# A change to a kernel

A Trainium2 kernel in raw Bass. Each change is traced through the code before it is run; then its result is given, and at the end why.

## The inputs

From the reference program:

~~~python
kernel_name = 'mk_prb_d2_jaxref_r8_28e499'
~~~

The reference program's inputs, by name, type and shape:

~~~text
L0_attn_x: float32 [32, 256, 128]
L0_attn_rms_w: float32 [128]
L0_attn_in_proj: float32 [128, 512]
L0_attn_conv_w: float32 [256, 4]
L0_attn_conv_b: float32 [256]
L0_attn_x_proj: float32 [256, 40]
L0_attn_dt_w: float32 [8, 256]
L0_attn_dt_b: float32 [256]
L0_attn_A_log: float32 [256, 16]
L0_attn_D: float32 [256]
L0_attn_out_proj: float32 [256, 128]
L0_ffn_Wr: float32 [128, 8]
L0_ffn_br: float32 [8]
L0_ffn_W1: float32 [8, 128, 512]
L0_ffn_b1: float32 [8, 512]
L0_ffn_W2: float32 [8, 512, 128]
L0_ffn_b2: float32 [8, 128]
L1_attn_Wq_down: float32 [128, 1024]
L1_attn_Wk_down: float32 [128, 1024]
L1_attn_Wv_down: float32 [128, 1024]
L1_attn_Wq_up_c: float32 [64, 4]
L1_attn_Wq_up_e: float32 [64, 4]
L1_attn_Wk_up_c: float32 [64, 4]
L1_attn_Wk_up_e: float32 [64, 4]
L1_attn_Wv_up: float32 [64, 8]
L1_attn_Wc: float32 [128, 128]
L1_ffn_wg: float32 [128, 128]
L1_ffn_we: float32 [128, 128, 128]
~~~

## The kernel

This version passes the check below. Parts that the changes do not touch are left out, as marked.

~~~python
from contextlib import ExitStack
import numpy as np
import concourse.bass as bass
from concourse import mybir
F32 = mybir.dt.float32
BF16 = mybir.dt.bfloat16
ALU = mybir.AluOpType
ACT = mybir.ActivationFunctionType
AX = mybir.AxisListType
P = 128
NTOK = 32 * 256
NT = NTOK // P
D = 128
L = 256
EPS = 1e-5
T0 = 512
J0 = T0 // P
IT0 = NTOK // T0
HALF = 2
S = 16
RANK = 8
E0 = 8
FB = 4
TOP_P = 0.8
B_AT, DT_AT = 64, 96
class Signal:
    def __init__(self, sem, per):
        self.sem, self.per = sem, per
    def at(self, c, k):
        return c * self.per + (2 * self.per + k)
def layer0(nc, ctx, t, dram, b_d):
    def sb(name, shape, dt=F32):
        return ctx.enter_context(nc.sbuf_tensor(name, shape, dt))
    def signal(name, per):
        return Signal(ctx.enter_context(nc.semaphore(name)), per)
    def sem(name):
        return ctx.enter_context(nc.semaphore(name))
    XC, XT = 6, (NT - J0) // 6
# ... lines 39 to 43 left out
    A = sb("A", [P, HALF, S]); Dp = sb("Dp", [P, HALF]); outproj = sb("outproj", [P, HALF, D])
# ... lines 45 to 49 left out
    XN = sb("XN", [P, J0, D]); XR = sb("XR", [P, J0, D]); xrT = sb("xrT", [P, T0])
# ... lines 51 to 63 left out
    dA = ctx.enter_context(nc.psum_tensor("dA", [P, HALF, T0], F32))
    UP = [ctx.enter_context(nc.psum_tensor(f"UP{i}", [P, 512], F32)) for i in range(2)]
    DN = ctx.enter_context(nc.psum_tensor("DN", [P, 512], F32))
    Cp = [ctx.enter_context(nc.psum_tensor(f"Cp{i}", [P, 512], F32)) for i in range(2)]
    FRO = ctx.enter_context(nc.psum_tensor("FRO", [P, 512], F32))
    front = signal("front", 11)
# ... lines 70 to 81 left out
    xn_ready = signal("xn_ready", 4); dbx_ready = signal("dbx_ready", S); y_init = signal("y_init", 1)
# ... lines 83 to 114 left out
    WD, WDT = flat[:, 0:3 * HEADS * LAT].rearrange("p (n c) -> p n c", n=3), flat[:, 3 * HEADS * LAT:4 * HEADS * LAT]
    BD = H[:].rearrange("p a b c -> p (a b c)")[:, 0:3 * 4 * DH].rearrange("p (n r h d) -> p n r h d", n=3, r=2, h=2)
# ... lines 117 to 126 left out
    FIRST, OTHERS = slice(0, J0), slice(J0, NT)
    STATS_END = 2 * XC
    PROJ0 = 8
    def pipeline(fore, start, slot, end, eng, between=lambda s: None, finish=None):
        def stage_and_slot(s, it, par, first=False):
            if finish is None:
                slot(s, it, par, first=first)
                fore(s, it + 1, 1 - par)
            else:
                fore(s, it + 1, 1 - par)
                slot(s, it, par, first=first)
                finish(s, it, False)
# ... lines 139 to 155 left out
    def _(sp):
# ... lines 157 to 172 left out
        def load_b(k, it, par):
            src = b_d[par if k < S // 2 else 1 - par]
            if k == S // 2:
                sp.wait_ge(b_stored.sem, b_stored.at(it + 1, 16))
                sp.sem_inc(sp_paced, 1)
            sp.wait_ge(dbx_ready.sem, dbx_ready.at(it, 2 * k - 2))
            pair = 2 * k % S
            sp.dma_start(Bs[:, k % 2], src[pair:pair + 2, :].unsqueeze(0).to_broadcast([P, 2, T0])).then_inc(b_loaded[k % 2].sem, 16)
        def slot(s, it, par, first=False, final=False):
            if s % 2 == 1 and not (final and s + 3 >= S):
                load_b((s + 3) // 2, it, par)
        def fore(s, n, q):
            if s == 9:
                sp.wait_ge(dt_copied.sem, dt_copied.at(n, 1))
                sp.dma_start(b_d[q], dtB[B_AT:B_AT + S, :]).then_inc(b_stored.sem, 16)
        def start():
            load_b(S // 2, -1, 1)
            load_b(S // 2 + 1, -1, 1)
        pipeline(fore, start, slot, lambda it, par: None, sp)
    LOADED = 16 * len(loads)
    @block.tensor
    def _(pe):
# ... lines 195 to 212 left out
        def up(e, it, par, blocks):
            q = par if e < E0 else 1 - par
            if e == E0 and blocks[0] == 0:
                pe.wait_ge(xT_copied.sem, xT_copied.at(it + 1, 1))
            for f in blocks:
                k = e * FB + f
                pe.wait_ge(relu_done.sem, relu_done.at(it, k - 1))
                nc.tensor.matmul(UP[k % 2][:], W1[:, e % E0, f * P:(f + 1) * P], xnT[:, q, :], start=True, stop=True).then_inc(upf.sem, 1)
        def down(e, it, tiles):
            if tiles[0] == 0:
                pe.wait_ge(relu_done.sem, relu_done.at(it, (e + 1) * FB))
                pe.wait_ge(acc_done.sem, acc_done.at(it, e))
            for j in tiles:
                for f in range(FB):
                    last = nc.tensor.matmul(DN[:, j * P:(j + 1) * P], hT[:, e % 2, f, j * P:(j + 1) * P], W2[:, e, f, :],
                                            start=(f == 0), stop=(f == FB - 1))
            if tiles[-1] == J0 - 1:
                last.then_inc(downf.sem, 1)
        def output(it, par, tiles, last_one=False):
            if tiles[0] == 0:
                if not last_one:
                    pe.wait_ge(gT_copied.sem, gT_copied.at(it + 1, 1))
                pe.wait_ge(yz_done.sem, yz_done.at(it, 1))
            for j in tiles:
                nc.tensor.matmul(FRO[:, j * P:(j + 1) * P], gT[:, par, :], b2[:, j, :], start=True, stop=False)
                for h in range(HALF):
                    last = nc.tensor.matmul(FRO[:, j * P:(j + 1) * P], y[:, par, h, j * P:(j + 1) * P], outproj[:, h, :],
                                            start=False, stop=(h == 1))
            if tiles[-1] == J0 - 1:
                last.then_inc(outf.sem, 1)
        def make_c(s, it, par):
            q = par if s < S else 1 - par
            if s == S:
                pe.wait_ge(cc_done.sem, cc_done.at(it + 1, 1))
            pe.wait_ge(prod_done.sem, prod_done.at(it, s - 1))
            nc.tensor.matmul(Cp[s % 2][:], sel[:, s % S, :], CC[:, q, :], start=True, stop=True).then_inc(cready.sem, 1)
        def start():
            pe.wait_ge(wloaded, 16 * (len(wloads) + J0))
            up(E0, -1, 1, range(FB))
            make_c(S, -1, 1)
        def slot(s, it, par, first=False, final=False):
            more_up = not (final and s == S - 2)
            if s % 2 == 1:
# ... lines 256 to 266 left out
        def fore(s, n, q):
            if s == 2:
                pe.wait_ge(xn_ready.sem, xn_ready.at(n, 2))
                pe.wait_ge(gT_copied.sem, gT_copied.at(n - 1, 1))
                pe.wait_ge(x_done.sem, x_done.at(n - 2, 1))
# ... lines 272 to 274 left out
            elif s == 3:
                pe.wait_ge(xn_ready.sem, xn_ready.at(n, 3))
                pe.wait_ge(xT_copied.sem, xT_copied.at(n, 1))
                for j in range(J0):
# ... lines 279 to 313 left out
        def between(s):
            if PROJ0 <= s < PROJ0 + 6:
                project((s - PROJ0) // 2, (s - PROJ0) % 2)
        pipeline(fore, start, slot, lambda it, par: output(it, par, range(J0), last_one=True), pe, between)
    @block.scalar
    def _(act):
# ... lines 320 to 323 left out
        def roots(tiles, stat_step, root_done):
            act.wait_ge(stat_step, 7)
            nc.scalar.activation(stats[:, tiles, 0], q1[:, tiles], ACT.Sqrt).then_inc(root_done, 1)
            act.wait_ge(stat_step, 15)
            nc.scalar.activation(stats[:, tiles, 0], q2[:, tiles], ACT.Sqrt).then_inc(root_done, 1)
        roots(FIRST, stat_step, root_done)
        act.wait_ge(prep, 1)
        def project(n, part):
            if part == 0:
                act.wait_ge(wT, n + 1)
                nc.scalar.copy(WDT, dA[:].rearrange("p h t -> p (h t)")).then_inc(wTc, 1)
                return
            act.wait_ge(wE, n + 1)
            e = Cp[0][:, 0:256].rearrange("p (b r d) -> p b r d", r=2, d=2 * DH)
            if n == 2:
                nc.scalar.copy(wvg[:, 0:P].rearrange("p (b d) -> p b d", b=8), e[:, :, 0, :]).then_inc(wTc, 1)
            else:
                nc.scalar.copy(t["wq" if n == 0 else "wk"][:].rearrange("p (b d) -> p b d", b=8), e[:, :, 0, :])
                nc.scalar.copy(t["wqr" if n == 0 else "wkr"][:].rearrange("p (b d) -> p b d", b=8), e[:, :, 1, :]).then_inc(wTc, 1)
        def between(s):
            if PROJ0 <= s < PROJ0 + 6:
                project((s - PROJ0) // 2, (s - PROJ0) % 2)
            if s == STATS_END:
                roots(OTHERS, stat_step2, root_done2)
        def make_da(s, it, par):
            q = par if s < S else 1 - par
            if s == S:
                act.wait_ge(delta_done.sem, delta_done.at(it + 1, 1))
            act.wait_ge(scan_done.sem, scan_done.at(it, s))
            for h in range(HALF):
                nc.scalar.activation(dA[:, h, :].rearrange("p (b l) -> p b l", l=L)[:, :, 1:L],
                                     delta[:, q, h, :].rearrange("p (b l) -> p b l", l=L)[:, :, 1:L],
                                     ACT.Exp, scale=A[:, h, s % S:s % S + 1]).then_inc(da_ready.sem, 1)
        def relus(e, it, blocks):
            for f in blocks:
                k = e * FB + f
                act.wait_ge(upf.sem, upf.at(it, k + 1))
                if f == 0:
                    act.wait_ge(downf.sem, downf.at(it, e - 1))
                nc.scalar.activation(hT[:, e % 2, f, :], UP[k % 2][:], ACT.Relu, bias=b1[:, e % E0, f:f + 1]).then_inc(relu_done.sem, 1)
        def start():
            relus(E0, -1, range(FB))
            act.wait_ge(blanked, 1)
            make_da(S, -1, 1)
        def slot(s, it, par, first=False, final=False):
            if s % 2 == 0 and not (final and s == S - 2):
                relus(s // 2 + 1, it, range(0, 2))
            if not (final and s + 1 >= S):
                make_da(s + 1, it, par)
        def finish(s, it, final):
            if s % 2 == 0 and not (final and s == S - 2):
                relus(s // 2 + 1, it, range(2, FB))
        def delta_input(h, n):
            if h == 0:
                act.wait_ge(xi_done.sem, xi_done.at(n, 1))
            act.wait_ge(front.sem, front.at(n, 9 + h))
            nc.scalar.activation(umax[:, h, :], FRO[:], ACT.Relu, bias=dtb[:, h:h + 1])
            nc.scalar.activation(soft[:, h, :], FRO[:], ACT.Abs, bias=dtb[:, h:h + 1]).then_inc(u_done.sem, 1)
# ... lines 382 to 429 left out
    def _(pool):
# ... lines 431 to 437 left out
        def make_dbx(s, it, par):
            q = par if s < S else 1 - par
            if s == S:
                pool.wait_ge(dx_done.sem, dx_done.at(it + 1, 1))
            k = s // 2
            pool.wait_ge(b_loaded[k % 2].sem, b_loaded[k % 2].at(it, 16 * (k // 2 + 1)))
            pool.wait_ge(scan_done.sem, scan_done.at(it, s - 1))
            nc.gpsimd.tensor_tensor(dBx[:, s % 2], dx[:, q], Bs[:, k % 2, s % 2, :].unsqueeze(1).to_broadcast([P, HALF, T0]),
                                    ALU.mult).then_inc(dbx_ready.sem, 1)
        def slot(s, it, par, first=False, final=False):
            if not (final and s + 1 >= S):
                make_dbx(s + 1, it, par)
        def fore(s, n, q):
            def wide(v):
                return v[:, bass.ds(n * J0, J0)].unsqueeze(2).to_broadcast([P, J0, D])
            xs = X[:, bass.ds(n * J0, J0), :]
            if s == 0:
# ... lines 455 to 457 left out
                pool.sem_inc(paced, 1)
                nc.gpsimd.tensor_tensor(XR[:], xs, wide(mean), ALU.subtract).then_inc(xn_ready.sem, 1)
                pool.wait_ge(xn_ready.sem, xn_ready.at(n, 1))
                nc.gpsimd.tensor_tensor(XN[:], XR[:], wide(rstd), ALU.mult).then_inc(xn_ready.sem, 1)
            elif s == 1:
                pool.wait_ge(xn_ready.sem, xn_ready.at(n, 2))
                nc.gpsimd.tensor_tensor(XR[:], XN[:], wide(rrms), ALU.mult).then_inc(xn_ready.sem, 1)
            elif s == 2:
                pool.wait_ge(x_done.sem, x_done.at(n - 2, 1))
                pool.sem_inc(paced, 1)
                nc.gpsimd.tensor_tensor(FF[:, q], XN[:], xs, ALU.add).then_inc(xn_ready.sem, 1)
            elif s == 11:
                other = pr[:].unsqueeze(2).to_broadcast([P, J0, E0, E0])
# ... lines 471 to 490 left out
    def _(dve):
# ... lines 492 to 494 left out
        def norms(tiles, stat_step, root_done):
            token_stats(nc, dve, tiles, stats, mean, rstd, q1, q2, stat_step, root_done)
            r, b = rstd[:, tiles], q2[:, tiles]
            dve.wait_ge(stat_step, 12)
            nc.vector.tensor_tensor(b, b, r, ALU.mult).then_inc(stat_step, 1)
            dve.wait_ge(stat_step, 13)
            nc.vector.tensor_tensor(b, b, r, ALU.mult).then_inc(stat_step, 1)
            dve.wait_ge(stat_step, 14)
            nc.vector.tensor_scalar(b, b, EPS, None, ALU.add).then_inc(stat_step, 1)
            inverse_root(nc, dve, rrms[:, tiles], b, stats[:, tiles, 0], stat_step, root_done, 15, 2)
# ... lines 505 to 530 left out
        def add(s, it, par):
            if s == 0:
                dve.wait_ge(y_init.sem, y_init.at(it, 1))
            dve.wait_ge(prod_done.sem, prod_done.at(it, s + 1))
            dve.wait_ge(add_done.sem, add_done.at(it, s))
            nc.vector.tensor_tensor(y[:, par], y[:, par], H[:, s % 2], ALU.add).then_inc(add_done.sem, 1)
        def close(it, par):
            add(S - 1, it, par)
            dve.wait_ge(add_done.sem, add_done.at(it, S))
            nc.vector.tensor_tensor(y[:, par], y[:, par], zs[:, par], ALU.mult).then_inc(yz_done.sem, 1)
        def store(it, par):
            dve.wait_ge(outf.sem, outf.at(it, 1))
            dve.wait_ge(acc_done.sem, acc_done.at(it, E0))
            nc.vector.tensor_tensor(X[:, bass.ds(it * J0, J0), :], FRO[:].rearrange("p (j d) -> p j d", d=D), FF[:, par],
                                    ALU.add).then_inc(x_done.sem, 1)
        def restatistic(it):
            dve.wait_ge(x_done.sem, x_done.at(it, 1))
            for j in range(J0):
                last = nc.vector.bn_stats(stats[:, bass.ds(it * J0 + j, 1), :].rearrange("p o s -> p (o s)"),
                                          X[:, bass.ds(it * J0 + j, 1), :].rearrange("p o d -> p (o d)"))
            last.then_inc(restat.sem, 1)
        def accumulate(e, it, par):
            dve.wait_ge(downf.sem, downf.at(it, e + 1))
            dve.wait_ge(acc_done.sem, acc_done.at(it, e))
            if e == 0:
                dve.wait_ge(xn_ready.sem, xn_ready.at(it, 4))
            for j in range(J0):
                last = nc.vector.scalar_tensor_tensor(FF[:, par, j, :], DN[:, j * P:(j + 1) * P], gate[:, par, j, e:e + 1],
                                                      FF[:, par, j, :], ALU.mult, ALU.add)
            last.then_inc(acc_done.sem, 1)
        def slot(s, it, par, first=False, final=False):
            dve.wait_ge(da_ready.sem, da_ready.at(it, 2 * s + 2))
            dve.wait_ge(dbx_ready.sem, dbx_ready.at(it, s + 1))
# ... lines 564 to 580 left out
        def end(it, par):
            accumulate(E0 - 1, it, par)
            close(it, par)
            store(it, par)
            restatistic(it)
        def seqs(ap):
            return ap.rearrange("p (b l) -> p b l", l=L)
        def over(v, n=E0):
            return v.unsqueeze(2).to_broadcast([P, J0, n])
        def fore(s, n, q):
            def gstep(ins, k):
                ins.then_inc(gate_step.sem, 1)
                dve.wait_ge(gate_step.sem, gate_step.at(n, k))
# ... lines 594 to 619 left out
            elif s == 10:
                dve.wait_ge(hi_done.sem, hi_done.at(n, 1))
                nc.vector.scalar_tensor_tensor(rest[:], hi[:], split[0:3 * S, 0:1], FRO[0:3 * S, :], ALU.mult, ALU.add).then_inc(rest_done.sem, 1)
            elif s == 11:
                dve.wait_ge(mid_done.sem, mid_done.at(n, 1))
                dve.wait_ge(cready.sem, cready.at(n - 2, S))
                nc.vector.scalar_tensor_tensor(CC[:, q, :], mid[:], split[0:3 * S, 1:2], rest[:], ALU.mult, ALU.add).then_inc(cc_done.sem, 1)
                dve.wait_ge(gexp.sem, gexp.at(n, 1))
                gstep(nc.vector.tensor_reduce(g4[:, 1, :], pe_[:], AX.X, ALU.add), 4)
# ... lines 629 to 652 left out
NSEQ = NTOK // L
HEADS, LAT, DH = 16, 64, 8
GROUPS = 4
HG = HEADS // GROUPS
TERMS = ((0, 0), (0, 1), (0, 2), (1, 0), (1, 1), (2, 0))
KQ = len(TERMS) * DH
SCALE = 1.0 / float(np.sqrt(DH))
E1, CAP = 128, 32
NSLOT = E1 * CAP
# ... lines 662 to 678 left out
def inverse_root(nc, dve, out, v, root, stat_step, root_done, k, r):
    dve.wait_ge(root_done, r)
    nc.vector.reciprocal(out, root).then_inc(stat_step, 1)
    dve.wait_ge(stat_step, k + 1)
    nc.vector.tensor_tensor(root, out, out, ALU.mult).then_inc(stat_step, 1)
    dve.wait_ge(stat_step, k + 2)
    nc.vector.tensor_tensor(root, root, v, ALU.mult).then_inc(stat_step, 1)
    dve.wait_ge(stat_step, k + 3)
    nc.vector.tensor_scalar(root, root, -0.5, 1.5, ALU.mult, ALU.add).then_inc(stat_step, 1)
    dve.wait_ge(stat_step, k + 4)
    nc.vector.tensor_tensor(out, out, root, ALU.mult).then_inc(stat_step, 1)
def layer1(nc, ctx, t, dram, scratch):
    def sb(name, shape, dt=F32):
        return ctx.enter_context(nc.sbuf_tensor(name, shape, dt))
    def signal(name, per):
        return Signal(ctx.enter_context(nc.semaphore(name)), per)
    def sem(name):
        return ctx.enter_context(nc.semaphore(name))
# ... lines 697 to 705 left out
    XN = sb("XN2", [P, 2, J1, D]); XM = sb("XM2", [P, J1, D]); xnT = sb("xnT2", [P, L])
    t1 = sb("t1", [P, 2, L]); t2 = sb("t2", [P, 2, L]); QK = sb("QK", [P, 2, L]); R1 = sb("R1", [P, 2, L])
    SPL = sb("SPL", [P, 3, 2, L], BF16)
    QS = [sb(f"QS{i}", [64, HEADS, L], BF16) for i in range(2)]
    KS = [sb(f"KS{i}", [64, HEADS, L], BF16) for i in range(2)]
    V = [sb(f"V{i}", [P, J1, HEADS, DH + 1]) for i in range(2)]; VN = sb("VN", [P, 2, J1, HEADS, DH])
    PT = sb("PT", [P, 2, 1536])
    OSB = sb("OSB", [P, GROUPS, L]); rec = sb("rec", [P, HEADS]); YN = sb("YN", [P, J1, HEADS, DH]); yT = sb("yT", [P, L])
    NM = sb("NM", [P, J1, HEADS]); NR = sb("NR", [P, J1, HEADS]); NMS = sb("NMS", [P, J1, P // HEADS, HEADS], BF16)
    NMT = sb("NMT", [3 * HEADS, L], BF16)
    mx = sb("mx", [P, J1, 8]); ix = sb("ix", [P, J1, 8], mybir.dt.uint32); ef = sb("ef", [P, J1, 2])
    MK = sb("MK", [P, J1, 2, P], BF16); cs = sb("cs", [P, 2, P]); loc = sb("loc", [P, J1, 2])
    zeros = sb("zeros", [P, 2 * NTOK * D // (P * NSEQ)])
    SS = [ctx.enter_context(nc.psum_tensor(f"SS{i}", [P, 1536], F32)) for i in range(2)]
    FR = ctx.enter_context(nc.psum_tensor("FR", [P, 512], F32))
    OT = ctx.enter_context(nc.psum_tensor("OT", [P, 2, L], F32))
    FRb = FR[:].bitcast(BF16)
    fr_x = signal("fr_x", 1); fr_vg = signal("fr_vg", 1); fr_qk = signal("fr_qk", 1); fr_rot = signal("fr_rot", 1)
    fr_route = signal("fr_route", 2); fr_nm = signal("fr_nm", 1); fr_o = signal("fr_o", 2); fr_y = signal("fr_y", 1)
    fr_wc = signal("fr_wc", 1); p1 = signal("p1", GROUPS); p2 = signal("p2", GROUPS); pv = signal("pv", GROUPS)
    xT_done = signal("xT_done", 1); v_done = signal("v_done", 1); part_done = signal("part_done", 2)
    nm_copied = signal("nm_copied", 1); exp_done = signal("exp_done", GROUPS); ot_copied = signal("ot_copied", 2)
    yT_done = signal("yT_done", 1)
    top = signal("top", 4); rope = signal("rope", 2); route = signal("route", 13); max_done = signal("max_done", 8)
    nm_step = signal("nm_step", 4); epi = signal("epi", 4); x_upd = signal("x_upd", 1)
    xn_ready = signal("xn_ready1", 2); rest = signal("rest1", 3); v_placed = signal("v_placed", 1)
    xn_stored = signal("xn_stored", 16); parts_out = signal("parts_out", 16); parts_in = [signal(f"parts_in{i}", 16 * 12) for i in range(2)]
    nm_out = signal("nm_out", 16); nm_in = signal("nm_in", 16)
    loaded = sem("loaded1"); stat_step = sem("stat_step1"); root_done = sem("root_done1"); we_loaded = sem("we_loaded")
# ... lines 735 to 741 left out
    LOADED = 16 * len(loads)
    parts_d, nm_d, xn_d, y_d = scratch["parts"], scratch["nm"], scratch["xn"], scratch["y"]
    def schedule(eng, norm=None, front=None, split=None, pass1=None, maxima=None, pass2=None, values=None, epilogue=None):
        def do(piece, *args):
            if piece is not None:
                piece(*args)
        def step(c, par, normed=True, fronted=True, passed1=True, passed2=True, closed=True):
            other = 1 - par
            for g in range(GROUPS):
                if passed1:
                    do(pass1, g, c + 1, other)
                if g == 0:
                    if fronted:
                        do(front, 0, c + 2, par)
                    if closed:
                        do(values, GROUPS - 1, c - 1, other)
                    if fronted:
                        do(front, 1, c + 2, par)
                if g == 1 and fronted:
                    do(front, 3, c + 2, par)
                if g == 2 and closed:
                    do(epilogue, 2, c - 1, other)
                if g == 3 and fronted:
                    do(front, 5, c + 2, par)
                if passed2:
                    do(pass2, g, c, par)
                if g == 0 and fronted:
                    do(front, 2, c + 2, par)
                if g == 1 and fronted:
                    do(split, 0, c + 2, par)
                if g == 1 and closed:
                    do(epilogue, 0, c - 1, other)
                if g == 2:
                    if closed:
                        do(epilogue, 3, c - 1, other)
                    if normed:
                        do(norm, c + 3, other)
                if g == 3 and passed1:
                    do(maxima, c + 1, other)
                if passed2 and g:
                    do(values, g - 1, c, par)
                if g == 1:
                    if closed:
                        do(epilogue, 1, c - 1, other)
                    if fronted:
                        do(split, 1, c + 2, par)
                if g == 2 and fronted:
                    do(front, 4, c + 2, par)
        do(norm, 0, 0)
        step(-2, 0, passed1=False, passed2=False, closed=False)
        step(-1, 1, passed2=False, closed=False)
        step(0, 0, closed=False)
        with eng.Fori(0, NSEQ // 2 - 2) as i:
            for k in range(2):
                step(i * 2 + (1 + k), 1 - k)
        step(NSEQ - 3, 1, normed=False)
        step(NSEQ - 2, 0, normed=False, fronted=False)
        step(NSEQ - 1, 1, normed=False, fronted=False, passed1=False)
        step(NSEQ, 0, normed=False, fronted=False, passed1=False, passed2=False)
    @block.sync
    def _(sp):
        for dst, src in loads:
            sp.dma_start(dst, src, allow_slow_non_contiguous=True).then_inc(loaded, 16)
        sp.wait_ge(poolset, 2)
        sp.wait_ge(stat_step, 1)
        sp.sem_inc(xn_stored.sem, 32)
        sp.sem_inc(parts_out.sem, 32)
        for half in range(2):
            sp.sem_inc(parts_in[half].sem, 2 * 16 * 12)
        sp.sem_inc(nm_out.sem, 32)
        sp.sem_inc(nm_in.sem, 32)
        def norm(c, par):
            sp.wait_ge(xn_ready.sem, xn_ready.at(c, 2))
            sp.dma_start(xn_d.rearrange("(i p) d -> p i d", p=P)[:, bass.ds(c * J1, J1), :], XN[:, par]).then_inc(xn_stored.sem, 16)
            sp.dma_start(WE[:, bass.ds(c * (E1 // NSEQ), E1 // NSEQ), :],
                         dram["L1_ffn_we"].rearrange("e d f -> d e f")[:, bass.ds(c * (E1 // NSEQ), E1 // NSEQ), :]).then_inc(we_loaded, 16)
            sp.dma_start(y_d.rearrange("(p c r) d -> p c (r d)", p=P, c=NSEQ)[:, bass.ds(c, 1), :],
                         zeros[:].unsqueeze(1)).then_inc(yzero, 16)
        def load(half, c, par):
            sp.wait_ge(p2.sem, p2.at(c - 2, 2 * half + 2))
            heads = slice(half * HEADS // 2, (half + 1) * HEADS // 2)
            src = parts_d[par].rearrange("(h d) (r q t) -> d r q h t", d=DH, r=3, q=2)
            for n, term in enumerate(TERMS):
                for q, dst in enumerate((QS, KS)):
                    sp.dma_start(dst[par][DH * n:DH * n + DH, heads, :], src[:, term[q], q, heads, :]).then_inc(parts_in[half].sem, 16)
        def split(k, c, par):
            if k == 1:
                sp.wait_ge(rest.sem, rest.at(c, 3))
                for half in range(2):
                    sp.wait_ge(parts_in[half].sem, parts_in[half].at(c - 2, 16 * 12))
                sp.dma_start(parts_d[par], SPL[:].rearrange("p r q t -> p (r q t)")).then_inc(parts_out.sem, 16)
        def front(k, c, par):
            if k == 4:
                sp.wait_ge(parts_out.sem, parts_out.at(c, 16))
                load(0, c, par)
        def maxima(c, par):
            sp.wait_ge(nm_copied.sem, nm_copied.at(c, 1))
            sp.wait_ge(nm_in.sem, nm_in.at(c - 1, 16))
            sp.dma_start(nm_d[par], NMT[:]).then_inc(nm_out.sem, 16)
            sp.wait_ge(nm_out.sem, nm_out.at(c, 16))
            sp.dma_start(QS[par][KQ:KQ + 3, :, :], nm_d[par].rearrange("(r h) t -> r h t", r=3)).then_inc(nm_in.sem, 16)
        def pass1(g, c, par):
            if g == 0:
                load(1, c, par)
        schedule(sp, norm=norm, front=front, split=split, pass1=pass1, maxima=maxima)
        sp.wait_ge(xn_stored.sem, xn_stored.at(NSEQ - 1, 16))
        sp.wait_ge(nm_in.sem, nm_in.at(NSEQ - 1, 16))
        sp.wait_ge(we_loaded, 16 * NSEQ)
        sp.wait_ge(yzero, 16 * NSEQ)
    @block.tensor
    def _(pe):
        for s in (fr_x, fr_vg, fr_qk, fr_rot, fr_route, fr_nm, fr_o, fr_y, fr_wc, p1, p2, pv):
            pe.sem_inc(s.sem, 2 * s.per)
        pe.wait_ge(loaded, LOADED)
        pe.wait_ge(poolset, 2)
        pe.wait_ge(stat_step, 1)
        def front(k, c, par):
            if k == 0:
                pe.wait_ge(nm_copied.sem, nm_copied.at(c - 2, 1))
                pe.wait_ge(route.sem, route.at(c - 1, 10))
                pe.wait_ge(xn_ready.sem, xn_ready.at(c, 2))
                for j in range(J1):
                    last = nc.tensor.transpose(FR[:, j * P:(j + 1) * P], XN[:, par, j, :], ident[:])
                last.then_inc(fr_x.sem, 1)
            elif k == 1:
                pe.wait_ge(xT_done.sem, xT_done.at(c, 1))
                for j in range(J1):
                    last = nc.tensor.matmul(FR[:, 2 * j * P:2 * (j + 1) * P], xnT[:, j * P:(j + 1) * P], wvg[:], start=True, stop=True)
                last.then_inc(fr_vg.sem, 1)
            elif k == 2:
                pe.wait_ge(v_done.sem, v_done.at(c, 1))
                pe.wait_ge(top.sem, top.at(c, 4))
                for q, w in enumerate((wq, wk)):
                    last = nc.tensor.matmul(FR[:, q * L:(q + 1) * L], w[:], xnT[:], start=True, stop=True)
                last.then_inc(fr_qk.sem, 1)
            elif k == 3:
                pe.wait_ge(rope.sem, rope.at(c, 1))
                for q, w in enumerate((wqr, wkr)):
                    last = nc.tensor.matmul(FR[:, q * L:(q + 1) * L], w[:], xnT[:], start=True, stop=True)
                last.then_inc(fr_rot.sem, 1)
            else:
                j = k - 4
                if j == 0:
                    pe.wait_ge(rope.sem, rope.at(c, 2))
                    pe.wait_ge(x_upd.sem, x_upd.at(c - 3, 1))
                    pe.wait_ge(route.sem, route.at(c, 4))
                else:
                    pe.wait_ge(route.sem, route.at(c, 6))
                rhs = MK[:, j, :, :].rearrange("p c e -> p (c e)")
                nc.tensor.matmul(FR[:, 0:2 * P], tri[:], rhs, start=True, stop=True)
                nc.tensor.matmul(FR[:, 2 * P:4 * P], ones[:], rhs, start=True, stop=True).then_inc(fr_route.sem, 1)
        def pass1(g, c, par):
            S_ = SS[1]
            if g % 2 == 0:
                pe.wait_ge(parts_in[g // 2].sem, parts_in[g // 2].at(c, 16 * 12))
            pe.wait_ge(max_done.sem, max_done.at(c, 2 * g))
            nc.tensor.matmul(S_[:, 0:512], identb[:], maskq[:].rearrange("p a b -> p (a b)"), start=True, stop=False)
            for j in range(HG):
                h = HG * g + j
                nc.tensor.matmul(S_[:, j * P:(j + 1) * P], QS[par][0:KQ, h, 0:P], KS[par][0:KQ, h, 0:P], start=False, stop=(j == HG - 1))
            for b in range(2):
                bank = S_[:, 512 * (b + 1):512 * (b + 2)]
                for j in range(2):
                    h = HG * g + 2 * b + j
                    nc.tensor.matmul(bank[:, j * L:(j + 1) * L], QS[par][0:KQ, h, P:L], KS[par][0:KQ, h, :], start=(j == 0), stop=False)
                last = nc.tensor.matmul(bank.rearrange("p (j k) -> p j k", j=2)[:, :, P:L], identb[:], maskq[:, 0:2, :], start=False, stop=True)
            last.then_inc(p1.sem, 1)
        def maxima(c, par):
            pe.wait_ge(nm_step.sem, nm_step.at(c, 4))
            if isinstance(c, int) and c == NSEQ - 1:
                pe.wait_ge(x_upd.sem, x_upd.at(c - 2, 1))
            else:
                pe.wait_ge(route.sem, route.at(c + 1, 10))
            for j in range(J1):
                last = nc.tensor.transpose(FRb[:, j * P:(j + 1) * P], NMS[:, j, :, :].rearrange("p r h -> p (r h)"), identb[:])
            last.then_inc(fr_nm.sem, 1)
        def values(g, c, par):
# ... lines 919 to 924 left out
            for j in range(HG):
                h, rows = HG * g + j, slice(32 * j, 32 * j + DH + 1)
                nc.tensor.matmul(OT[rows, g % 2, :], V[par][:, 0, h, :], PT[:, g % 2, j * L:(j + 1) * L],
                                 start=True, stop=False, tile_position=(0, 32 * j))
                last = nc.tensor.matmul(OT[rows, g % 2, P:L], V[par][:, 1, h, :], PT[:, g % 2, 1024 + j * P:1024 + (j + 1) * P],
                                        start=False, stop=True, tile_position=(0, 32 * j))
            last.then_inc(pv.sem, 1)
        def pass2(g, c, par):
            S_ = SS[0]
# ... lines 934 to 936 left out
            for b in range(2):
                bank = S_[:, 512 * b:512 * (b + 1)]
                for j in range(2):
                    h = HG * g + 2 * b + j
                    nc.tensor.matmul(bank[:, j * L:(j + 1) * L], KS[par][0:KQ + 3, h, 0:P], QS[par][0:KQ + 3, h, :], start=(j == 0), stop=False)
                nc.tensor.matmul(bank.rearrange("p (j q) -> p j q", j=2)[:, :, 0:P], identb[:], maskk[:, 0:2, :], start=False, stop=True)
            nc.tensor.matmul(S_[:, 1024:1536], identb[:], maskk[:].rearrange("p a b -> p (a b)"), start=True, stop=False)
            for j in range(HG):
                h = HG * g + j
                last = nc.tensor.matmul(S_[:, 1024 + j * P:1024 + (j + 1) * P], KS[par][0:KQ + 3, h, P:L], QS[par][0:KQ + 3, h, P:L],
                                        start=False, stop=(j == HG - 1))
            last.then_inc(p2.sem, 1)
        def epilogue(k, c, par):
            if k < J1:
                if k == 0:
                    pe.wait_ge(ot_copied.sem, ot_copied.at(c, 2))
                    if not isinstance(c, int) or c < NSEQ - 3:
                        pe.wait_ge(rope.sem, rope.at(c + 3, 2))
                    elif c < NSEQ - 1:
# ... lines 956 to 958 left out
                else:
                    pe.wait_ge(epi.sem, epi.at(c, 2))
                for g in range(GROUPS):
                    last = nc.tensor.transpose(FR[:, g * P:(g + 1) * P], OSB[:, g, k * P:(k + 1) * P], ident[:])
                last.then_inc(fr_o.sem, 1)
# ... lines 964 to 968 left out
            else:
# ... lines 970 to 972 left out
                last.then_inc(fr_wc.sem, 1)
        schedule(pe, front=front, pass1=pass1, maxima=maxima, pass2=pass2, values=values, epilogue=epilogue)
    @block.scalar
    def _(act):
# ... lines 977 to 981 left out
        def front(k, c, par):
            if k == 0:
                act.wait_ge(fr_x.sem, fr_x.at(c, 1))
                act.wait_ge(fr_rot.sem, fr_rot.at(c - 1, 1))
                nc.scalar.copy(xnT[:], FR[:, 0:L]).then_inc(xT_done.sem, 1)
            elif k == 1:
                act.wait_ge(fr_vg.sem, fr_vg.at(c, 1))
                act.wait_ge(v_placed.sem, v_placed.at(c - 2, 1))
                vg = FR[:].rearrange("p (j v h d) -> p j v h d", j=J1, v=2, d=DH)
                nc.scalar.copy(VN[:, par], vg[:, :, 0, :, :]).then_inc(v_done.sem, 1)
        def split(k, c, par):
            act.wait_ge(rest.sem, rest.at(c, 1 + k))
            if k == 0:
                act.wait_ge(parts_out.sem, parts_out.at(c - 1, 16))
            nc.scalar.copy(SPL[:, k], (QK if k == 0 else R1)[:]).then_inc(part_done.sem, 1)
        def maxima(c, par):
            act.wait_ge(fr_nm.sem, fr_nm.at(c, 1))
            act.wait_ge(nm_out.sem, nm_out.at(c - 1, 16))
            nc.scalar.copy(NMT[:], FRb[0:3 * HEADS, 0:L]).then_inc(nm_copied.sem, 1)
        def pass2(g, c, par):
            act.wait_ge(p2.sem, p2.at(c, g + 1))
            act.wait_ge(pv.sem, pv.at(c, g - 1))
            nc.scalar.activation(PT[:, g % 2, :], SS[0][:], ACT.Exp, scale=SCALE).then_inc(exp_done.sem, 1)
        def values(g, c, par):
            if g % 2 == 1:
                k = g // 2
                act.wait_ge(pv.sem, pv.at(c, 2 * k + 2))
                act.wait_ge(fr_o.sem, fr_o.at(c - 1, 2))
                nc.scalar.copy(OSB[:, 2 * k:2 * k + 2, :], OT[:]).then_inc(ot_copied.sem, 1)
        def epilogue(k, c, par):
            if k == 2:
                act.wait_ge(fr_y.sem, fr_y.at(c, 1))
                act.wait_ge(fr_wc.sem, fr_wc.at(c - 1, 1))
                nc.scalar.copy(yT[:], FR[:, 0:L]).then_inc(yT_done.sem, 1)
        schedule(act, front=front, split=split, maxima=maxima, pass2=pass2, values=values, epilogue=epilogue)
    @block.gpsimd
    def _(pool):
        pool.sem_inc(xn_ready.sem, 2 * xn_ready.per)
        pool.sem_inc(rest.sem, 2 * rest.per)
        pool.sem_inc(v_placed.sem, 2)
        nc.gpsimd.memset(zeros[:], 0.0)
        nc.gpsimd.memset(ones[:], 1.0)
        nc.gpsimd.memset(carry[:], 0.0)
        for i in range(2):
            nc.gpsimd.memset(V[i][:], 1.0).then_inc(poolset, 1)
        pool.wait_ge(stat_step, 12)
        def norm(c, par):
            def wide(v):
                return v[:, bass.ds(c * J1, J1)].unsqueeze(2).to_broadcast([P, J1, D])
            pool.wait_ge(fr_x.sem, fr_x.at(c - 2, 1))
            pool.wait_ge(xn_stored.sem, xn_stored.at(c - 2, 16))
            nc.gpsimd.tensor_tensor(XM[:], X[:, bass.ds(c * J1, J1), :], wide(mean), ALU.subtract).then_inc(xn_ready.sem, 1)
            pool.wait_ge(xn_ready.sem, xn_ready.at(c, 1))
            nc.gpsimd.tensor_tensor(XN[:, par], XM[:], wide(rstd), ALU.mult).then_inc(xn_ready.sem, 1)
        def split(k, c, par):
            if k == 0:
                pool.wait_ge(rope.sem, rope.at(c, 2))
                nc.gpsimd.tensor_tensor(QK[:], t1[:], t2[:], ALU.add).then_inc(rest.sem, 1)
                pool.wait_ge(part_done.sem, part_done.at(c, 1))
                nc.gpsimd.tensor_tensor(R1[:], QK[:], SPL[:, 0], ALU.subtract).then_inc(rest.sem, 1)
            else:
                pool.wait_ge(part_done.sem, part_done.at(c, 2))
                nc.gpsimd.tensor_tensor(SPL[:, 2], R1[:], SPL[:, 1], ALU.subtract).then_inc(rest.sem, 1)
        def pass2(g, c, par):
            if g == 0:
                pool.wait_ge(v_done.sem, v_done.at(c, 1))
                pool.wait_ge(pv.sem, pv.at(c - 2, GROUPS))
                pool.sem_inc(pool_paced, 1)
                nc.gpsimd.tensor_copy(V[par][:, :, :, 0:DH], VN[:, par]).then_inc(v_placed.sem, 1)
        schedule(pool, norm=norm, split=split, pass2=pass2)
    @block.vector
    def _(dve):
        for s in (top, rope, route, max_done, nm_step, epi, x_upd):
            dve.sem_inc(s.sem, 2 * s.per)
        nc.vector.memset(OT[:], 0.0)
        nc.vector.memset(NMS[:], 0.0)
        for i in range(2):
            nc.vector.memset(KS[i][32:64], 1.0)
        dve.sem_inc(stat_step, 1)
        token_stats(nc, dve, slice(0, NT), stats, mean, rstd, q1, q2, stat_step, root_done)
        dve.wait_ge(poolset, 2)
        def step(ins, c, k):
            ins.then_inc(route.sem, 1)
            dve.wait_ge(route.sem, route.at(c, k))
        def front(k, c, par):
            fr = FR[:].rearrange("p (q t) -> p q t", q=2)
            tiles = bass.ds(c * J1, J1)
            wide = lambda v: v[:].unsqueeze(1).to_broadcast([P, 2, L])
            if k == 1:
                dve.wait_ge(fr_vg.sem, fr_vg.at(c, 1))
                dve.wait_ge(v_done.sem, v_done.at(c, 1))
                dve.wait_ge(route.sem, route.at(c - 1, 13))
                dve.sem_inc(paced, 1)
                for j in range(J1):
                    nc.vector.max(mx[:, j, :], FR[:, (2 * j + 1) * P:(2 * j + 2) * P]).then_inc(top.sem, 1)
                dve.wait_ge(top.sem, top.at(c, J1))
                dve.sem_inc(paced, 1)
                for j in range(J1):
                    nc.vector.max_index(ix[:, j, :], mx[:, j, :], FR[:, (2 * j + 1) * P:(2 * j + 2) * P]).then_inc(top.sem, 1)
            elif k == 2:
                dve.wait_ge(fr_qk.sem, fr_qk.at(c, 1))
                dve.wait_ge(rest.sem, rest.at(c - 1, 1))
                nc.vector.tensor_tensor(t1[:], fr, wide(cos), ALU.mult).then_inc(rope.sem, 1)
            elif k == 3:
                dve.wait_ge(fr_rot.sem, fr_rot.at(c, 1))
                nc.vector.tensor_tensor(t2[:], fr, wide(sin), ALU.mult).then_inc(rope.sem, 1)
                dve.wait_ge(top.sem, top.at(c, 2 * J1))
                step(nc.vector.tensor_copy(ef[:], ix[:, :, 0:2]), c, 1)
                step(nc.vector.tensor_copy(EF[:, tiles, :], ef[:]), c, 2)
                step(nc.vector.tensor_copy(EU[:, tiles, :], ix[:, :, 0:2]), c, 3)
                nc.vector.tensor_tensor(MK[:], iota[:].unsqueeze(1).unsqueeze(1).to_broadcast([P, J1, 2, P]),
                                        ef[:].unsqueeze(3).to_broadcast([P, J1, 2, P]), ALU.is_equal).then_inc(route.sem, 1)
            elif k >= 4:
                j = k - 4
                dve.wait_ge(fr_route.sem, fr_route.at(c, j + 1))
                fv = FR[:].rearrange("p (s e) -> p s e", e=P)
                n = 4 + 4 * j
                step(nc.vector.tensor_tensor(cs[:], fv[:, 0:2, :], carry[:], ALU.add), c, n + 1)
                step(nc.vector.tensor_tensor(carry[:], fv[:, 2:4, :], carry[:], ALU.add), c, n + 2)
                step(nc.vector.tensor_tensor(cs[:], cs[:], MK[:, j, :, :], ALU.mult), c, n + 3)
                step(nc.vector.tensor_reduce(loc[:, j, :], cs[:], AX.X, ALU.add), c, n + 4)
                if j == J1 - 1:
                    nc.vector.tensor_copy(LG[:, tiles, :], mx[:, :, 0:2])
                    nc.vector.tensor_copy(LOC[:, tiles, :], loc[:]).then_inc(route.sem, 1)
        def pass1(g, c, par):
            dve.wait_ge(p1.sem, p1.at(c, g + 1))
            if g == 0:
                dve.wait_ge(nm_step.sem, nm_step.at(c - 1, 4))
            nc.vector.tensor_reduce(NM[:, 0, HG * g:HG * g + HG], SS[1][:, 0:512].rearrange("p (h k) -> p h k", h=HG),
                                    AX.X, ALU.max, negate=True).then_inc(max_done.sem, 1)
            nc.vector.tensor_reduce(NM[:, 1, HG * g:HG * g + HG], SS[1][:, 512:1536].rearrange("p (h k) -> p h k", h=HG),
                                    AX.X, ALU.max, negate=True).then_inc(max_done.sem, 1)
            if g == GROUPS - 1:
                dve.wait_ge(max_done.sem, max_done.at(c, 8))
                dve.wait_ge(fr_nm.sem, fr_nm.at(c - 1, 1))
                nc.vector.tensor_copy(NMS[:, :, 0, :], NM[:]).then_inc(nm_step.sem, 1)
                dve.wait_ge(nm_step.sem, nm_step.at(c, 1))
                nc.vector.tensor_tensor(NR[:], NM[:], NMS[:, :, 0, :], ALU.subtract).then_inc(nm_step.sem, 1)
                dve.wait_ge(nm_step.sem, nm_step.at(c, 2))
                nc.vector.tensor_copy(NMS[:, :, 1, :], NR[:]).then_inc(nm_step.sem, 1)
                dve.wait_ge(nm_step.sem, nm_step.at(c, 3))
                nc.vector.tensor_tensor(NMS[:, :, 2, :], NR[:], NMS[:, :, 1, :], ALU.subtract).then_inc(nm_step.sem, 1)
        def offsets(n):
            if n == 0:
                dve.wait_ge(route.sem, route.at(NSEQ - 1, 13))
            for i in range(n * NT // 8, (n + 1) * NT // 8):
                if i >= 2:
                    dve.wait_ge(offs, i - 1)
                nc.vector.scalar_tensor_tensor(junk[:, i % 2, :], iota[:], EF[:, i, 1:2], carry[:, 0, :], ALU.is_equal, ALU.mult,
                                               accum_out=off[:, i:i + 1]).then_inc(offs, 1)
        def epilogue(k, c, par):
            if isinstance(c, int) and c >= NSEQ - 3 and k != 2 and not (c == NSEQ - 3 and k == 0):
                offsets(3 * (c - NSEQ + 3) + min(k, 2) - 1)
            if k < J1:
# ... lines 1136 to 1149 left out
        schedule(dve, front=front, pass1=pass1, epilogue=epilogue)
        dve.wait_ge(offs, NT)
def experts1(nc, ctx, t, dram, scratch, out):
    def sb(name, shape, dt=F32):
        return ctx.enter_context(nc.sbuf_tensor(name, shape, dt))
    def sem(name):
        return ctx.enter_context(nc.semaphore(name))
    X, ident, WE, carry, iota = t["X"], t["ident"], t["WE"], t["carry"], t["iota"]
    EF, EU, LG, LOC = t["EF"], t["EU"], t["LG"], t["LOC"]
    xn_d, y_d = scratch["xn"], scratch["y"]
    U32 = mybir.dt.uint32
    NG = NSLOT // P
    NV = 2
    FAR = float(1 << 20)
    off = t["off"]
    W = sb("W", [P, NT, 2]); wd = sb("wd", [P, NT])
    VAL = sb("VAL", [P, NT, 2, NV], BF16)
    lo_u = sb("lo_u", [P, NT, 2], U32); hi_u = sb("hi_u", [P, NT, 2], U32)
    lo_e = sb("lo_e", [P, NT, 2]); hi_e = sb("hi_e", [P, NT, 2]); ok = sb("ok", [P, NT, 2])
    A = sb("A1", [P, 2, 2, 2, P], BF16); G = sb("G1", [P, 2, 4, NG], BF16); R = sb("R1c", [P, 2, 4, NV, NG], BF16)
    mhi = sb("mhi", [P, NG]); mlo = sb("mlo", [P, NG]); m1 = sb("m1", [P, NG]); m2 = sb("m2", [P, NG])
    gi = sb("gi", [P, NG], U32); si = sb("si", [P, NG], U32)
    XG = sb("XG", [P, NG, D]); XGT = sb("XGT", [P, 2, 4, P]); YB = sb("YB", [P, 2, 4, D])
    YC = sb("YC", [P, 2, 2, 8, D])
    MAP = ctx.enter_context(nc.psum_tensor("MAP", [P, 512], F32))
    TR = [ctx.enter_context(nc.psum_tensor(f"TR{i}", [P, 512], F32)) for i in range(2)]
    EO = [ctx.enter_context(nc.psum_tensor(f"EO{i}", [P, 512], F32)) for i in range(2)]
# ... lines 1177 to 1224 left out
    def _(act):
        act.wait_ge(bulk, 1)
        nc.scalar.activation(wd[:], wd[:], ACT.Exp).then_inc(gexp, 1)
        for b in range(8):
            act.wait_ge(transposed, b + 1)
            if b >= 2:
                act.wait_ge(applied, b - 1)
            nc.scalar.copy(XGT[:, b % 2].rearrange("p k q -> p (k q)"), TR[b % 2][:]).then_inc(tr_copied, 1)
    @block.gpsimd
    def _(pool):
# ... lines 1235 to 1246 left out
        for b in range(8):
            for k in range(4):
                g = 4 * b + k
                nc.gpsimd.indirect_dma_start(out=XG[:, g, :], out_offset=None, in_=xn_d, in_offset=bass.IndirectOffsetOnAxis(ap=gi[:, g:g + 1], axis=0),
                                             bounds_check=NTOK - 1, oob_is_err=False).then_inc(gathered[b], 16)
        for b in range(8):
            pool.wait_ge(copied, b + 1)
            for k in range(4):
                g = 4 * b + k
                nc.gpsimd.indirect_dma_start(out=y_d, out_offset=bass.IndirectOffsetOnAxis(ap=si[:, g:g + 1], axis=0), in_=YB[:, b % 2, k, :], in_offset=None,
                                             bounds_check=2 * NTOK - 1, oob_is_err=False).then_inc(scattered[b % 2], 16)
    @block.vector
    def _(dve):
        nc.vector.tensor_tensor(wd[:], LG[:, :, 1], LG[:, :, 0], ALU.subtract).then_inc(bulk, 1)
        n = [1]
        def step(ins):
            ins.then_inc(bulk, 1)
            n[0] += 1
            dve.wait_ge(bulk, n[0])
# ... lines 1266 to 1278 left out
            def wide(v, m):
                return v[:, 2 * i:2 * i + 2, :].rearrange("p i c -> p (i c)").unsqueeze(2).to_broadcast([P, 4, m])
# ... lines 1281 to 1285 left out
        def dstep(ins):
            ins.then_inc(decoded, 1)
            m[0] += 1
            dve.wait_ge(decoded, m[0])
# ... lines 1290 to 1316 left out
def constants():
# ... lines 1318 to 1326 left out
    c["c_tri8"] = np.tile(np.tril(np.ones((E0, E0), np.float32)).reshape(1, -1), (P, 1))
    split = np.zeros((P, 2), np.float32)
# ... lines 1329 to 1340 left out
    c["c_maskq"], c["c_maskk"] = np.tile(q, (1, HG)).astype(bf16), np.tile(q.T, (1, HG)).astype(bf16)
    c["c_tri"] = np.triu(np.ones((P, P), np.float32)).astype(bf16)
    c["c_iota"] = np.tile(np.arange(P, dtype=np.float32), (P, 1))
# ... lines 1344 to 1348 left out
def build(nc, dram, out):
    def scr(name, shape, dt):
        return nc.dram_tensor(name, shape, dt, kind="Internal").ap()
# ... lines 1352 to 1357 left out
    with ExitStack() as ctx:
        def sb(name, shape, dt=F32):
            return ctx.enter_context(nc.sbuf_tensor(name, shape, dt))
# ... lines 1361 to 1367 left out
        t.update(WE=sb("WE", [P, E1, D]), carry=sb("carry", [P, 2, P]), EF=sb("EF", [P, NT, 2]), EU=sb("EU", [P, NT, 2], U32),
                 LG=sb("LG", [P, NT, 2]), LOC=sb("LOC", [P, NT, 2]), off=sb("off", [P, NT]), iota=sb("iota", [P, P]))
# ... lines 1370 to 1373 left out
_INS = ['L0_attn_x', 'L0_attn_rms_w', 'L0_attn_in_proj', 'L0_attn_conv_w', 'L0_attn_conv_b', 'L0_attn_x_proj', 'L0_attn_dt_w',
# ... lines 1375 to 1377 left out
def kernel(**inputs):
# ... lines 1379 to 1384 left out
    for name, a in given.items():
        arrays[f"in_{name}"] = a
        dram[name] = nc.dram_tensor(f"in_{name}", a.shape, mybir.dt.from_np(a.dtype), kind="ExternalInput").ap()
    out = nc.dram_tensor("out_0", (NTOK, D), F32, kind="ExternalOutput").ap()
# ... lines 1389 to 1392 left out
~~~

## The check

Each version is built for the chip and then run in the instruction-level simulator with its race detector on. The run must end, and the outputs must be finite and agree with the reference within bounds. A version can fail by a data race, a semaphore race, a deadlock, NaN or inf, wrong values, a read of memory that it has not written, or a refusal by the build. The simulator fills memory that was never written with NaN and refuses most reads of bytes that still belong to an earlier tile. The race detector takes semaphore waits and drains, with what follows from them, as order. Queue order serves between TensorE's matmuls and transposes, except in the row-tile case below; on another engine it does not order a compute instruction's write after an earlier compute instruction's read, whatever the distance. It also counts as data races, when nothing orders them, two engines on one PSUM bank and 32-partition quadrant, reads included; two matmuls from different row tiles of one tiling mode into one bank and quadrant; and two Pool instructions in which different Q7 cores both read or both write the same 16 partitions, the cores being counted from each operand's start partition. A wait on an engine's compute instruction covers its earlier compute instructions. Most reads of SBUF or PSUM bytes last written under another tensor's name are refused, padding included.

## Change 1, to the kernel above

~~~diff
--- before.py
+++ after.py
@@ -787,9 +787,19 @@
                         do(split, 1, c + 2, par)
                 if g == 2 and fronted:
                     do(front, 4, c + 2, par)
-        do(norm, 0, 0)
-        step(-2, 0, passed1=False, passed2=False, closed=False)
-        step(-1, 1, passed2=False, closed=False)
+        for c in range(2):
+            do(norm, c, c)
+        for c in range(2):
+            for k in range(4):
+                do(front, k, c, c)
+            for k in range(2):
+                do(split, k, c, c)
+            for k in range(4, 6):
+                do(front, k, c, c)
+        for g in range(GROUPS):
+            do(pass1, g, 0, 0)
+        do(maxima, 0, 0)
+        do(norm, 2, 0)
         step(0, 0, closed=False)
         with eng.Fori(0, NSEQ // 2 - 2) as i:
             for k in range(2):
@@ -831,7 +841,9 @@
                     sp.wait_ge(parts_in[half].sem, parts_in[half].at(c - 2, 16 * 12))
                 sp.dma_start(parts_d[par], SPL[:].rearrange("p r q t -> p (r q t)")).then_inc(parts_out.sem, 16)
         def front(k, c, par):
-            if k == 4:
+            if k == 5 and isinstance(c, int) and c == 0:
+                load(1, c, par)
+            if k == 4 and not (isinstance(c, int) and c == 1):
                 sp.wait_ge(parts_out.sem, parts_out.at(c, 16))
                 load(0, c, par)
         def maxima(c, par):
@@ -840,8 +852,11 @@
             sp.dma_start(nm_d[par], NMT[:]).then_inc(nm_out.sem, 16)
             sp.wait_ge(nm_out.sem, nm_out.at(c, 16))
             sp.dma_start(QS[par][KQ:KQ + 3, :, :], nm_d[par].rearrange("(r h) t -> r h t", r=3)).then_inc(nm_in.sem, 16)
+            if isinstance(c, int) and c == 0:
+                sp.wait_ge(parts_out.sem, parts_out.at(1, 16))
+                load(0, 1, 1)
         def pass1(g, c, par):
-            if g == 0:
+            if g == 0 and not (isinstance(c, int) and c == 0):
                 load(1, c, par)
         schedule(sp, norm=norm, front=front, split=split, pass1=pass1, maxima=maxima)
         sp.wait_ge(xn_stored.sem, xn_stored.at(NSEQ - 1, 16))
@@ -1028,6 +1043,7 @@
         def norm(c, par):
             def wide(v):
                 return v[:, bass.ds(c * J1, J1)].unsqueeze(2).to_broadcast([P, J1, D])
+            pool.wait_ge(xn_ready.sem, xn_ready.at(c - 1, 2))
             pool.wait_ge(fr_x.sem, fr_x.at(c - 2, 1))
             pool.wait_ge(xn_stored.sem, xn_stored.at(c - 2, 16))
             nc.gpsimd.tensor_tensor(XM[:], X[:, bass.ds(c * J1, J1), :], wide(mean), ALU.subtract).then_inc(xn_ready.sem, 1)
~~~

### Trace

1. Hunks.
- H1, `schedule`: `norm(0)`, `step(-2)`, `step(-1)` become norm 0, norm 1; for c = 0, 1 front 0..3, split 0..1, front 4..5; pass1 g 0..3 of c = 0; maxima 0; norm 2. All five engines; FR, XN, XM, xnT, t1/t2, QK, R1, SPL, MK, SS[1].
- H2, SP `front`: `load(1,0,0)` at k = 5; `load(0,1,1)` dropped from k = 4.
- H3, SP `maxima`: for c = 0, a `parts_out.at(1,16)` wait and `load(0,1,1)`.
- H4, SP `pass1`: `load(1,0,0)` dropped.
- H5, Pool `norm`: new wait `xn_ready.at(c - 1, 2)`.

2. Counts. `at(c,k) = c*per + 2*per + k`, with a preset of 2·per. The old prologue ran norm 0, 1, 2, fronts and splits of c = 0 and 1, pass1 of c = 0, maxima 0. The new one runs the same set with the same parities. SP loads: (0,0), (1,0), (0,1) once each; (1,1) still comes from `pass1(0,1,1)` in `step(0)`. Totals are unchanged; only order moves.

3. XM. Does norm 1's subtract overwrite XM while norm 0's multiply reads it? xn_ready starts at 4, norm 0 gives 5 and 6. H5 for c = 1 waits at(0,2) = 6, the multiply's increment. For c = 0 it waits at(-1,2) = 4, the preset. For c = 31 it waits 66, which Pool's own norm 30 gave. XN[:,1] is a different half from XN[:,0]. Norm 2 waits `fr_x.at(0,1)` = 3 and `xn_stored.at(0,16)` = 48 before rewriting XN[:,0].

4. xn_stored: is 48 ambiguous? SP norm 0 issues the XN store (32→48). SP norm 1 waits only `xn_ready.at(1,2)` = 8, then issues a second store on the same semaphore (→64). Pool norm 1 waits `xn_stored.at(-1,16)` = 32 only. So nothing makes store 0 complete before store 1 is issued. The Trainium skill, "DMA: Bandwidth & Descriptors", says that with two DMAs in flight on one semaphore, the later one's increments can fill the count for the earlier. The wait of 48 is in Pool norm 2.

5. How did the old order close this? Store 1 was issued in `step(-2)` at g = 2, after SP's `rest.at(0,3)` wait and the `parts_d` store. Those waits chain from xn_ready 6 through PE and DVE, none through xn_stored. The first wait on 48 was norm 2 in `step(-1)`, long after store 1 was issued. In steady state, store c+1 follows norm c+1, which waits for store c−1 only; the wait for store c is in norm c+2, later in Pool order than norm c+1. So the structure "wait 48, second DMA not ordered after it" is the same as before in terms of semaphore order. Is there an indirect cover? The skill's same page says a semaphore increment is a strongly ordered write, landing after earlier writes of that SDMA engine. In the old order the next DMA completion SP awaited after store 0 was `parts_out.at(0,16)` in front 4, at g = 2: order there is `pass2`, `norm(c+3)`, then `front 4`. So store 1 was issued before that wait. In `step(-2)` no earlier DMA wait beyond presets exists (`parts_in.at(-2,192)` = 192 ≤ 384). The old prologue therefore also had stores 0 and 1 unordered, separated only by time. The change shortens the time, not the order relation; a detector working on waits sees the same graph, with Pool's wait of 48 reached when the count is long at 64. That is evidence from the order graph, not proof; the risk stays open at low weight.

6. FR, c = 0. PE front 0 waits `nm_copied.at(-2,1)` = 1, `route.at(-1,10)` = 23 (preset 26), xn_ready 6. The chain xT_done, v_done/top, rope 1, rope 2 with route 4, route 6 is unchanged within a chunk. PE front 5 waits `route.at(0,6)` = 32, after both DVE reads of FR in front 4.

7. FR, c = 0 to c = 1. PE `front(0,1)` waits `route.at(0,10)` = 36: j = 1, n = 8, n+2 = 10, the last FR read of front 5. Closed. ACT's xnT rewrite waits `fr_rot.at(0,1)`. DVE front 1 waits `route.at(0,13)` before rewriting mx. t1 waits `rest.at(0,1)`; t2 follows via fr_rot, itself after rope 1. MK rewrite: DVE already passed `fr_route.at(0,2)`, and its own read ended at route 11.

8. PE `maxima(0)` writes FRb after `nm_step.at(0,4)` and `route.at(1,10)` = 49; DVE gives route 49 in `front(5,1)`, ahead of its pass1. Then `front(0,2)` waits `nm_copied.at(0,1)`, preceded in `step(0)` only by `pass1(0,1)`.

9. QK, R1, SPL. Pool `split(0,1)` waits `rope.at(1,2)`; its earlier `part_done.at(0,2)` wait covers ACT's reads of QK and R1, and DVE's `rest.at(0,1)` only part of Pool's own. Pool's reads of QK (rest 2) and R1 (rest 3): the QK write of c = 1 follows rope(1,2). The R1 write waits `part_done.at(1,1)`, where ACT waited `parts_out.at(0,16)`, after `rest.at(0,3)`. QK write against the R1-subtract's read of QK (rest 2 = at(0,2)): ACT `split(1,0)` waits `rest.at(0,2)`, then ACT `front(0,1)` increments xT_done, which leads through PE front 1..3 to rope(1,2). That line closes it. SPL rewrite is behind `parts_out.at(0,16)`.

10. SP order: store parts 0 (48); front 4 waits 48, `load(0,0)` waits `p2.at(-2,2)` = 2; `load(1,0)` waits 4; preset 8. `split(1,1)` waits `rest.at(1,3)`, `parts_in.at(-1,192)` = 384, stores parts_d[1] (64). parts_out: the second store comes after SP's own wait on 48, and ACT's wait on 48 precedes rest(1,3). Unambiguous.

11. parts_in[0]: could `load(0,1)` fill PE's wait of at(0,192) = 576? It is issued in `maxima(0)` after `nm_copied.at(0,1)`, which follows fr_nm, after PE passed 576 in `pass1(0,0)`. H3 closes it. parts_in[1]: `load(1,1)` comes later still on SP, after PE's g = 2 wait. `load(0,1)` waits `p2.at(-1,2)` = 6, and parts_out 64 covers both loads of c = 1. `split(1,2)` waits 576 on both halves; loads of c = 1 are issued by then, as before, and SP knows through nm_copied that 576 was passed first.

12. Deadlock? `step(0)`: PE `pass1(0,1)` needs parts_in[0] 768 from `load(0,1)`, which needs nm_copied (ACT maxima, after its splits), all prologue work. PE `front(0,2)` needs xn_ready at(2,2) = 10 from Pool norm 2, whose waits are met by prologue work. SP norm 2 follows maxima; norm 3 needs `xn_stored.at(1,16)`. Front 4 for c = 1 waits `x_upd.at(-2,1)` = 1, preset 2. No cycle. ACT presets and parts of `pass2`, `values`, `epilogue` are left out.

13. QS rows 48..50 of par 0 are written in `maxima(0)`; loads write rows 0..47, pass1 reads 0:KQ. QS[1], KS[1] loads touch other tensors. The KS memset of rows 32:64 is ordered by SP's initial `stat_step` wait as before. No new operand, no new space.

14. Weighing. No certain fault is found. The riskiest new access is norm 1's write of XM, closed by `pool.wait_ge(xn_ready.sem, xn_ready.at(c - 1, 2))`. The residual risk is a semaphore race on xn_stored with stores 0 and 1 close together, whose order graph matches the old one. The forecast is a pass.

Verdict before the run: it passes the check (chance of passing: 80 in 100).

### Result

The version passed the check.

## Why change 1 passed

A near version failed with a semaphore race:

~~~text
SemaphoreRace: SP (I-5122) increments semaphore 196:parts_in0 from 576 to 592 and is not ordered after PE (I-5500)'s wait for it >= 576, which can be met by SP (I-5091) (incremented it to 400), SP (I-5092) (incremented it to 416), SP (I-5093) (incremented it to 432), SP (I-5094) (incremented it to 448), SP (I-5095) (incremented it to 464), SP (I-5096) (incremented it to 480), SP (I-5097) (incremented it to 496), SP (I-5098) (incremented it to 512), SP (I-5099) (incremented it to 528), SP (I-5100) (incremented it to 544), SP (I-5101) (incremented it to 560), SP (I-5102) (incremented it to 576) and also by SP (I-5092) (incremented it to 416), SP (I-5093) (incremented it to 432), SP (I-5094) (i [cut]
~~~

From that version to this one:

~~~diff
--- before.py
+++ after.py
@@ -844,5 +844,5 @@
             if k == 5 and isinstance(c, int) and c == 0:
                 load(1, c, par)
-            if k == 4:
+            if k == 4 and not (isinstance(c, int) and c == 1):
                 sp.wait_ge(parts_out.sem, parts_out.at(c, 16))
                 load(0, c, par)
@@ -853,4 +853,7 @@
             sp.wait_ge(nm_out.sem, nm_out.at(c, 16))
             sp.dma_start(QS[par][KQ:KQ + 3, :, :], nm_d[par].rearrange("(r h) t -> r h t", r=3)).then_inc(nm_in.sem, 16)
+            if isinstance(c, int) and c == 0:
+                sp.wait_ge(parts_out.sem, parts_out.at(1, 16))
+                load(0, 1, 1)
         def pass1(g, c, par):
             if g == 0 and not (isinstance(c, int) and c == 0):
~~~

The weak place is `parts_in[0]`, which every chunk's `load(0, …)` shares. It is preset to 384. The twelve DMAs of `load(0,0,0)` take it to 576, the value PE awaits in `pass1(0,0)`.

The message gives the rule: an increment past 576 must be ordered after that wait or after the increments that the wait counts, or different increments can meet it. The Trainium skill, "DMA: Bandwidth & Descriptors", agrees that a later DMA's completions can fill an earlier one's count.

The near version left `load(0,1,1)` at `if k == 4:`. After the preset only `load(0, …)` raises this semaphore, so I-5091 to I-5102 are the twelve of chunk 0 and I-5122 (576 to 592) is the first DMA of `load(0,1,1)`. Its `p2.at(-1,2)` = 6 is met by the preset 8, so it orders nothing.

In the original kernel PE ran `pass1(0,0)` before the fronts of chunk 1. The chain `rope.at(1,2)`, `rest.at(1,3)`, `parts_out.at(1,16)` therefore put the load behind PE's wait. The new prologue runs both fronts first, which breaks that protection.

This version moves the load into SP's `maxima(0)`, behind `sp.wait_ge(nm_copied.sem, nm_copied.at(c, 1))`. ACT's copy waits on `fr_nm`, which PE raises after passing both `parts_in` waits in `pass1`. The same line keeps `load(1,1,1)` behind PE's wait on `parts_in[1]`. The version was not run on a chip.

The trace in hindsight. Step 11 decided it: `load(0,1,1)` sits behind `nm_copied.at(0,1)`. Step 14 ranked the XM write riskiest, while the near version failed on `parts_in[0]`.

Step 13 is false in "ordered by SP's initial `stat_step` wait". That count comes from a bare `dve.sem_inc`, which the Trainium skill, "PSUM — Partial Sum Buffer", does not treat as a completion signal. The order comes through `rope.at(0,2)`, `rest.at(0,3)` and `parts_out.at(0,16)`.

Step 5's "sees the same graph" was a guess about the detector. The pass settles the `xn_stored` doubt for the checker only. Step 12 rested on left-out ACT presets and parts of `pass2`, `values` and `epilogue`.

To carry over. When a pipeline prologue is unrolled or reordered, take each semaphore that successive DMA batches share and, unless the consumer already knows batch c landed when it waits for batch c, find the wait chain that puts batch c+1's issue after the consumer's wait for batch c or after batch c's own increments. Waits with a negative chunk index may be met by the preset and then order nothing.
